# A change to a kernel

A Trainium2 kernel in raw Bass. Each change is traced through the code before it is run; then its result is given, and at the end why.

## The inputs

From the reference program:

~~~python
kernel_name = 'mk_seq_postln_d1_jaxref_r8_e687d2'
_drawn_inputs = setup_inputs
def setup_inputs(seed: int=0):
    np.random.seed(seed)
    _w = jnp.asarray
    def _L0_attn_setup():
        import jax, jax.numpy as jnp
        import numpy as np
        DIM = 128
        HEADS = 16
        HEAD_DIM = DIM // HEADS
        FEAT = 32
        B, N = (4, 512)
        def _elu1(x):
            return jnp.where(x > 0, x + 1.0, jnp.exp(x))
        key = jax.random.key(seed)
        k_x, k_qkv, k_proj, k_wo, k_bo = jax.random.split(key, 5)
        x = jax.random.normal(k_x, (B, N, DIM), dtype=jnp.float32)
        w_qkv = jax.random.normal(k_qkv, (DIM, 3 * DIM), dtype=jnp.float32) * (1.0 / np.sqrt(DIM))
        proj_matrix = jax.random.normal(k_proj, (HEADS, HEAD_DIM, FEAT), dtype=jnp.float32) * (1.0 / np.sqrt(HEAD_DIM))
        w_out = jax.random.normal(k_wo, (DIM, DIM), dtype=jnp.float32) * (1.0 / np.sqrt(DIM))
        b_out = jax.random.normal(k_bo, (DIM,), dtype=jnp.float32) * 0.01
        return {'x': x, 'w_qkv': w_qkv, 'proj_matrix': proj_matrix, 'w_out': w_out, 'b_out': b_out}
    _L0_attn_in = _L0_attn_setup()
    def _L0_ffn_setup():
        import jax, jax.numpy as jnp
        import numpy as np
        B, S, H, F, E = (4, 256, 128, 512, 8)
        key = jax.random.key(seed)
        ks = jax.random.split(key, 8)
        s = 1.0 / np.sqrt(H)
        sf = 1.0 / np.sqrt(F)
        return {'x': jax.random.normal(ks[0], (B, S, H), jnp.float32), 'wr': jax.random.uniform(ks[1], (H, E), jnp.float32, -s, s), 'br': jax.random.uniform(ks[2], (E,), jnp.float32, -s, s), 'w1': jax.random.uniform(ks[3], (E, H, F), jnp.float32, -s, s), 'b1': jax.random.uniform(ks[4], (E, F), jnp.float32, -s, s), 'w2': jax.random.uniform(ks[5], (E, F, H), jnp.float32, -sf, sf), 'b2': jax.random.uniform(ks[6], (E, H), jnp.float32, -sf, sf)}
    _L0_ffn_in = _L0_ffn_setup()
    _d = {'L0_attn_x': _L0_attn_in['x'], 'L0_attn_w_qkv': _L0_attn_in['w_qkv'], 'L0_attn_proj_matrix': _L0_attn_in['proj_matrix'], 'L0_attn_w_out': _L0_attn_in['w_out'], 'L0_attn_b_out': _L0_attn_in['b_out'], 'L0_ffn_wr': _L0_ffn_in['wr'], 'L0_ffn_br': _L0_ffn_in['br'], 'L0_ffn_w1': _L0_ffn_in['w1'], 'L0_ffn_b1': _L0_ffn_in['b1'], 'L0_ffn_w2': _L0_ffn_in['w2'], 'L0_ffn_b2': _L0_ffn_in['b2']}
    _x0 = _d['L0_attn_x']
    _d['L0_attn_x'] = jax.random.normal(jax.random.fold_in(jax.random.key(seed), 1), (4, 1024, 128), dtype=_x0.dtype)
    del _x0
    return _d
def setup_inputs(seed=0):
    import zlib
    import numpy as np
    out = dict(_drawn_inputs(seed))
    spreads = {}
    factors = {'L0_ffn_b1': 3.144}
    for name, (base, spread) in spreads.items():
        noise = np.random.default_rng([zlib.crc32(name.encode()), seed]).standard_normal(out[name].shape)
        drawn = base * np.exp(spread * noise) if base else spread * noise
        out[name] = jnp.asarray(drawn.astype(out[name].dtype))
    for name, factor in factors.items():
        out[name] = (out[name] * factor).astype(out[name].dtype)
    return out
~~~

## The kernel

This version passes the check below. Parts that the changes do not touch are left out, as marked.

~~~python
from contextlib import ExitStack
import concourse.bass as bass
from concourse import mybir
F32 = mybir.dt.float32
F32R = mybir.dt.float32r
BF16 = mybir.dt.bfloat16
I32 = mybir.dt.int32
ALU = mybir.AluOpType
ACT = mybir.ActivationFunctionType
AX = mybir.AxisListType
ENG = mybir.EngineType
P = 128
LN_EPS = 1e-5
DEN_EPS = 1e-8
def build(nc, x, w_qkv, proj, w_out, b_out, wr, br, w1, b1, w2, b2, out):
    B, N, D = x.shape
    H, HD, F = proj.shape
    E, _, FF = w1.shape
    T = B * N // P
    TB = N // P
    GT = 4
    G = T // GT
    NF = H * F
    C = NF // P
    HC = H // C
    CD = HC * HD
    FC = FF // P
    NT = T + E - 1
    CAP = B * N + P
    RW = D + 4
# ... lines 31 to 37 left out
    with ctx:
        def sb(name, shape, dt=F32):
            return ctx.enter_context(nc.sbuf_tensor(name, shape, dt))
        def sem(name):
            return ctx.enter_context(nc.semaphore(name))
        pair = [ctx.enter_context(nc.psum_tensor(f"pair{i}", [P, 1024], F32)) for i in range(3)]
        bank = [pair[i // 2][:, (i % 2) * 512:(i % 2 + 1) * 512] for i in range(6)]
        bank += [ctx.enter_context(nc.psum_tensor(f"bank{i}", [P, 512], F32)) for i in range(6, 8)]
        ident = sb("ident", [P, P])
        before = sb("before", [P, P], BF16)
# ... lines 48 to 70 left out
        WB = 6
# ... lines 72 to 77 left out
        region = sb("region", [P, E])
        region_up = sb("region_up", [P, E])
        x_all = sb("x_all", [P, T, D])
        xT_all = sb("xT_all", [P, 2, T * P], F32R)
        KB = 4
        kfeat = sb("kfeat", [P, KB, NF])
        VB = 2 * GT
# ... lines 85 to 88 left out
        kv_diag = sb("kv_diag", [P, B * 2 * D])
        QB = 4
        XR = 4
        qexp = sb("qexp", [P, QB, 512])
        qfeat = sb("qfeat", [P, 2, C, 512])
# ... lines 94 to 96 left out
        res = sb("res", [P, 2, GT, D])
# ... lines 98 to 100 left out
        rstd = sb("rstd", [P, 2, GT])
        shift = sb("shift", [P, 2, GT])
        x1 = sb("x1", [P, XR, GT, RW])
# ... lines 104 to 111 left out
        next_row = sb("next_row", [P, E])
# ... lines 113 to 117 left out
        tiles_f = sb("tiles_f", [1, E])
        ones_e = sb("ones_e", [1, E])
        first_tiles = sb("first_tiles", [1, E])
        left = sb("left", [1, E])
        kept = sb("kept", [1, E - 1])
        base = sb("base", [1, 1])
        tiles_end = sb("tiles_end", [1, E + 1])
        second_end = sb("second_end", [1, E + 1])
        second_tiles = sb("second_tiles", [1, E])
        both_tiles = sb("both_tiles", [1, E])
        jump = sb("jump", [1, E - 1])
# ... lines 129 to 206 left out
        den_pre = sem("den_pre")
        attn_pre = sem("attn_pre")
        log_ready = sem("log_ready")
        inv_ready = sem("inv_ready")
        newton_ready = sem("newton_ready")
# ... lines 212 to 221 left out
        x1_ready = sem("x1_ready")
# ... lines 223 to 230 left out
        row_ready = sem("row_ready")
        pick_ready = sem("pick_ready")
        next_ready = sem("next_ready")
        dest_ready = sem("dest_ready")
        scattered = [sem(f"scattered{i}") for i in range(XR)]
        tab_step = sem("tab_step")
# ... lines 237 to 254 left out
        TAB_E, TAB_A, TAB_B, TAB_C = 8, 14, 33, 49
        def reach(eng, s, count):
            if not isinstance(count, int) or count > 0:
                eng.wait_ge(s, count)
# ... lines 259 to 267 left out
        def product(out, weights, moving, spans, start=True):
            for w, m in ((0, 0), (0, 1), (1, 0)):
                for to, of in spans:
                    last = nc.tensor.matmul(out[:, to], weights[:, w, :], moving[:, m, of], start=(start and w + m == 0), stop=(w == 1))
# ... lines 272 to 288 left out
        num_bank, den_bank = bank[3], bank[6]
# ... lines 290 to 293 left out
        GA, GB = 4, 6
        NA, NB = [-((E * (P - 1) - g * GT * P) // P) for g in (GA, GB)]
        assert NA < XS < NB < NT and (NT - XS) * RW <= T * D and (NB - XS) * RW <= 2 * GT * D
        BATCHES = [range(0, 6), range(6, 12), range(12, 18), range(18, 22), range(22, 26), range(26, 29), range(29, 32), range(32, 35),
                   range(35, 37)]
        ALONE = BATCHES[-1][-1] + 1
        assert ALONE == NT - 2
        LAST_OF = {tiles[-1]: j for j, tiles in enumerate(BATCHES)}
# ... lines 302 to 309 left out
        assert sorted(t for tiles in NORMALISED_IN.values() for t in tiles) == list(range(ALONE - LAST_ROWS))
# ... lines 311 to 316 left out
        def _(sp):
# ... lines 318 to 343 left out
            def load_rows(t):
                reach(sp, xs_turned, t - XS + 1)
                at = offset(sp, ENG.SP, row_tab, t, E * CAP - P)
                sp.dma_start(row_slot(t), sorted_rows[bass.ds(at, P), :]).then_inc(xs_loaded[t % XS], 16)
            def load_weights(t):
                reach(sp, hid_pre, t - WB + 1)
                at = offset(sp, ENG.SP, e_tab, t, (E - 1) * FF, TAB_E)
# ... lines 351 to 382 left out
        def _(pool):
# ... lines 384 to 426 left out
            g_.iota(pad_rows[:, :, D:D + 1].bitcast(I32), pattern=[[0, PR], [0, 1]], base=NO_TOKEN, channel_multiplier=0).then_inc(pads_ready, 1)
            g_.memset(x1[:, :, :, :], 0.0).then_inc(zeroed, 1)
            def residual_base(g):
                tiles = slice(g * GT, (g + 1) * GT)
                pool.wait_ge(x_turned, (g + 1) * GT)
                g_.tensor_tensor(x_all[:, tiles, :], x_all[:, tiles, :],
                                 bout_sb[:, :].unsqueeze(1).to_broadcast([P, GT, D]), ALU.add).then_inc(xb_done, 1)
            def score_base(g):
                tiles = slice(g * GT, (g + 1) * GT)
                at = g * GT % VB
                pool.wait_ge(v_ready, (g + 1) * GT)
                pool.wait_ge(wout_ready, 2)
                g_.tensor_tensor(x_score[:, tiles, :], vals[:, at:at + GT, D:D + E],
                                 bout_score[:, :].unsqueeze(1).to_broadcast([P, GT, E]), ALU.add).then_inc(xw_ready, 1)
# ... lines 441 to 447 stand in the diff
                if g == 0:
                    pool.wait_ge(zeroed, 9)
                if g >= XR:
                    pool.wait_ge(scattered[ring], 16 * GT * (g // XR))
                g_.iota(x1[:, ring, :, D:D + 1].bitcast(I32), pattern=[[P, GT], [0, 1]], base=g * GT * P,
                        channel_multiplier=1).then_inc(number_ready, 1)
# ... lines 454 to 464 stand in the diff
                if 0 <= s - 4 < G:
                    scatter(s - 4, range(GT))
                if 0 <= s - 2 < G:
                    inverse_deviation(s - 2)
                    token_numbers(s - 2)
            last_token = pool.to_reg(B * N - 1)
            def inverse_deviations(j):
                at = slice(BATCHES[j][0], BATCHES[j][-1] + 1)
                pool.wait_ge(ve3_ready, j + 1)
                g_.tensor_tensor(rstd3[:, at], ve3[:, at], minus_half[:, 0:len(BATCHES[j])], ALU.pow).then_inc(rstd3_ready, 1)
            def store(t):
                pool.wait_ge(y_ready, t + 1)
                g_.indirect_dma_start(out=out_rows, out_offset=bass.IndirectOffsetOnAxis(ap=row_slot(t)[:, D:D + 1].bitcast(I32), axis=0),
                                      in_=row_slot(t)[:, 0:D], in_offset=None, bounds_check=last_token,
                                      oob_is_err=False).then_inc(stored, 16)
            def pair_sum(u):
                n = pair_sums(u)
                pool.wait_ge(k_done, 2 * u + 2)
                reach(pool, ksum_added, n - 1)
                at = 2 * u % KB
                g_.tensor_tensor(ksum[:, n % 2, :], kfeat[:, at, :], kfeat[:, at + 1, :], ALU.add).then_inc(ksum_ready, 1)
            for u in range(UT):
                if summed(u):
                    pair_sum(u)
                if u % 2:
                    score_base(u // 2)
# ... lines 491 to 509 stand in the diff
        @block.tensor
        def _(pe):
            mm = nc.tensor.matmul
            def keep_awake(n):
                for _ in range(n):
                    mm(bank[5][:, :], ones_bf[:, :], share[:, :].to_broadcast([P, 512]), start=True, stop=True)
# ... lines 516 to 519 left out
            for i in range(2):
                nc.tensor.transpose(bank[0][:, i * P:(i + 1) * P], wqkv_sb[:, i * D:(i + 1) * D], ident[:, :]).then_inc(w_turned, 1)
# ... lines 522 to 524 left out
            def feature_weights(i, out):
                mm(out, wT[:, i, :], proj_diag[:, :, :].rearrange("p h f -> p (h f)"), start=True, stop=True).then_inc(w_feat_pre, 1)
# ... lines 527 to 548 left out
            def add_to(a, weights, feats, start, stop):
                for k in range(C):
                    heads = slice(k * CD, (k + 1) * CD)
                    last = mm(kv_bank[heads, a * P:(a + 1) * P], weights(heads), feats[:, k * P:(k + 1) * P],
# ... lines 553 to 567 left out
            def turn_kv(b):
                pe.wait_ge(kvT_kept, b + 1)
                pe.wait_ge(k_done, min((b + 1) * TB + 2, T))
                for a in range(2):
                    last = nc.tensor.transpose(kvT_part[kvT_pair(b)][:, a * P:(a + 1) * P], kvT[:, a * P:(a + 1) * P], ident[:, :])
# ... lines 573 to 596 left out
            for u in range(UT + 3):
# ... lines 598 to 608 left out
                if 0 <= u - 1 < UT:
                    if u == UT:
                        q_chunk(0, 0)
                    add_kv(2 * u - 2)
                    if (u - 1) % UB:
                        add_pair_sum(u - 2)
# ... lines 615 to 632 stand in the diff
            def project(g):
                pe.wait_ge(attnT_ready, g + 1)
                reach(pe, res_ready, g)
                reach(pe, mid_ready, g)
                for i in range(GT):
                    last = mm(o_tiles[:, i // 2, i % 2, :], attnT[:, g % 2, i * P:(i + 1) * P], wout_sb[:, :],
                              start=True, stop=True)
                last.then_inc(out_pre, 1)
            def ranks(g):
                pe.wait_ge(onehot_ready, g + 1)
                reach(pe, next_ready, g)
                reach(pe, row_ready, g)
                if g < G - 3:
                    pe.wait_ge(mid_ready, g + 2)
                mm(rank_slots(g), before[:, :], onehot[:, :, :].rearrange("p i e -> p (i e)"), start=True, stop=False)
                for i in range(GT):
                    last = mm(rank_slots(g)[:, (i + 1) * E:(GT + 1) * E], ones_bf[:, :],
                              onehot[:, i:i + 1, :].to_broadcast([P, GT - i, E]), start=False, stop=(i == GT - 1))
                last.then_inc(rank_pre, 1)
            def group_step(s):
                if 0 < s < G:
                    q_chunk(s, 0)
                    q_chunk(s, 1)
                    q_chunk(s, 2)
# ... lines 657 to 663 stand in the diff
                    ranks(s - 3)
            w_at = {}
            def weights_of(t):
                w_at[t] = offset(pe, ENG.PE, w_tab, t, (E - 1) * WX)
                if t == 0:
                    pe.wait_ge(ffn_in, 16 * (FC + 1))
            def turn(t):
                pe.wait_ge(xs_loaded[t % XS], 16 * (t // XS + 1))
                reach(pe, xsT_ready, t)
                nc.tensor.transpose(xs_bank[:, 0:P], row_slot(t)[:, 0:D], ident[:, :]).then_inc(xs_turned, 1)
            def up(t):
                pe.wait_ge(xsT_ready, t + 1)
                pe.wait_ge(w1_loaded[t % WB], 16 * (t // WB + 1))
                reach(pe, hT_ready, FC * (t - 1))
                for k in range(FC):
                    last = mm(h_bank[t % 2][:, k * P:(k + 1) * P], w1_slot[:, t % WB, k * P:(k + 1) * P], xsT[:, t % 2, :],
                              start=True, stop=True)
                last.then_inc(hid_pre, 1)
            def down(t):
# ... lines 683 to 687 left out
                reach(pe, yx_ready, t - 3)
                for k in range(FC):
                    pe.wait_ge(hT_ready, FC * t + k + 1)
                    last = mm(y_bank[t % 4][:, 0:D], hT[:, t % 2, k * P:(k + 1) * P],
                              w2_sb[:, bass.ds(w_at[t] + k * D, D)], start=(k == 0), stop=(k == FC - 1))
                last.then_inc(y_pre, 1)
            def tile_step(s):
                if s + 2 < NT:
                    turn(s + 2)
                    weights_of(s + 2)
                if s + 1 < NT:
                    up(s + 1)
                down(s)
# ... lines 701 to 734 stand in the diff
            a_ = nc.scalar
            a_.preload_act_table_set("natural_log_exp_and_others")
            act.wait_ge(w_turned, 2)
            a_.copy(wT[:, :, :].rearrange("p a b -> p (a b)"), bank[0][:, 0:2 * P]).then_inc(w_turn_kept, 1)
            act.wait_ge(ident_ready, 1)
            a_.copy(wkv_part[:, 0, NF:NF + D], wqkv_sb[:, 2 * D:3 * D]).then_inc(w_high, 1)
            def high_weights(part, of):
                a_.copy(part[:, 0, 0:NF], of).then_inc(w_high, 1)
            act.wait_ge(w_feat_pre, 1)
            high_weights(wkv_part, bank[2][:, :])
            def keep_xT(g):
                act.wait_ge(x_turned, (g + 1) * GT)
                a_.copy(xT_all[:, 0, g * 512:(g + 1) * 512], xT_bank[:, :]).then_inc(xT_high, 1)
            def exp_keys(t):
                act.wait_ge(kv_pre, t + 1)
                reach(act, k_done, t - 2)
# ... lines 751 to 777 left out
            a_.copy(woutT[:, :], bank[4][:, 0:P]).then_inc(woutT_ready, 1)
# ... lines 779 to 788 left out
                if u % 2 == 0 and u // 2 + 1 < G:
                    keep_xT(u // 2 + 1)
            def inverse(g):
                act.wait_ge(den_pre, g + 1)
                reach(act, rden_ready, g - 1)
# ... lines 794 to 807 stand in the diff
                    exp_q(s, 1)
                if s < G:
                    exp_q(s, 2)
                if 0 <= s - 3 < G:
                    layer_norm(s - 3)
# ... lines 813 to 817 left out
            def keep_rows(t):
                act.wait_ge(xs_turned, t + 1)
                reach(act, hid_pre, t - 1)
                a_.copy(xsT[:, t % 2, :], xs_bank[:, 0:P]).then_inc(xsT_ready, 1)
                w_at[t] = offset(act, ENG.Activation, w_tab, t, (E - 1) * WX)
            def gelu(t):
                if t == 0:
                    act.wait_ge(b1_ready, 1)
                    act.wait_ge(attn_pre, G)
                reach(act, y_pre, t - 1)
                act.wait_ge(hid_pre, t + 1)
                for k in range(FC):
                    a_.activation(hT[:, t % 2, k * P:(k + 1) * P], h_bank[t % 2][:, k * P:(k + 1) * P], ACT.Gelu,
                                  bias=w2_sb[:, bass.ds(w_at[t] + (FF + D + k), 1)]).then_inc(hT_ready, 1)
            def tile_step(s):
                if s + 2 < NT:
                    keep_rows(s + 2)
                if s + 1 < NT:
# ... lines 836 to 856 stand in the diff
                at = slice(tiles[0] - ALONE, tiles[-1] + 1 - ALONE)
                act.wait_ge(mv3_ready, tiles[-1] + 1)
                a_.activation(log3[:, at], mv3[:, tiles[0]:tiles[-1] + 1, 1], ACT.Ln, bias=ln_eps[:, :]).then_inc(log3_ready, 1)
                act.wait_ge(log3_ready, n + 1)
                a_.activation(inv3[:, at], log3[:, at], ACT.Exp, bias=zero[:, :], scale=-0.5).then_inc(inv3_ready, 1)
            inverse_deviation(0, (NT - 2,))
            inverse_deviation(1, (NT - 1,))
        @block.vector
        def _(dve):
# ... lines 866 to 868 left out
            v.tensor_tensor(proj_diag[:, :, :], proj_sb[:, :].unsqueeze(1).to_broadcast([P, H, F]),
                            head_mask[:, :].unsqueeze(2).to_broadcast([P, H, F]), ALU.mult).then_inc(proj_ready, 1)
            dve.wait_ge(w_high, 1)
            v.tensor_tensor(wkv_part[:, 1, NF:NF + D], wqkv_sb[:, 2 * D:3 * D], wkv_part[:, 0, NF:NF + D].bitcast(F32),
                            ALU.subtract).then_inc(w_low, 1)
# ... lines 874 to 926 left out
            def q_features(g, k):
                n = g * C + k
                dve.wait_ge(q_exp, n + 1)
                reach(dve, attn_pre, g - 1)
                v.scalar_tensor_tensor(qfeat[:, g % 2, k, :], q_bank[n % QB][:, :], 1.0, qexp[:, (n + 2) % QB, :],
                                       ALU.max, ALU.min).then_inc(q_done, 1)
            q_features(0, 0)
            q_features(0, 1)
            keep_kv(B - 1)
            def newton_first(g):
                dve.wait_ge(inv_ready, g + 1)
                v.scalar_tensor_tensor(newton[:, :], den_bank[:, :], DEN_EPS, den_inv[:, g % 2, :],
                                       ALU.add, ALU.mult).then_inc(newton_ready, 1)
            def newton_second(g):
                dve.wait_ge(newton_ready, g + 1)
                v.scalar_tensor_tensor(newton[:, :], newton[:, :], 2.0, den_inv[:, g % 2, :],
                                       ALU.subtract, ALU.mult).then_inc(rden_ready, 1)
            def normalise(g):
                dve.wait_ge(rden_ready, g + 1)
                dve.wait_ge(attn_pre, g + 1)
                reach(dve, out_pre, g - 1)
                v.scalar_tensor_tensor(attnT[:, g % 2, :], num_bank[:, :], -1.0, newton[:, :],
                                       ALU.mult, ALU.mult).then_inc(attnT_ready, 1)
# ... lines 950 to 956 stand in the diff
                dve.wait_ge(xw_ready, g + 1)
                v.tensor_tensor(mid_score[:, g % 2, :, :].rearrange("p (a i) d -> p a i d", a=2), o_tiles[:, :, :, D:D + E],
                                x_score[:, g * GT:(g + 1) * GT, :].rearrange("p (a i) d -> p a i d", a=2),
                                ALU.add).then_inc(mid_ready, 1)
            def statistics(g, i):
                dve.wait_ge(res_ready, g + 1)
                v.bn_stats(stats[:, i, :], res[:, g % 2, i, :]).then_inc(stats_ready, 1)
            def moments(g, i):
                dve.wait_ge(stats_ready, GT * g + i + 1)
                v.bn_aggr(mean_var[:, g % 2, i, :], stats[:, i, :]).then_inc(mv_ready, 1)
            def add_epsilon(g):
                dve.wait_ge(mv_ready, GT * (g + 1))
                v.tensor_scalar(var_eps[:, g % 2, :], mean_var[:, g % 2, :, 1], LN_EPS, None, ALU.add).then_inc(ve_ready, 1)
# ... lines 970 to 976 stand in the diff
                par = g % 2
                dve.wait_ge(rstd_ready, g + 1)
                dve.wait_ge(mid_ready, g + 1)
                v.tensor_tensor(scaled[:, :, :], mid_score[:, par, :, :], rstd[:, par, :].unsqueeze(2).to_broadcast([P, GT, E]),
                                ALU.mult).then_inc(scaled_ready, 1)
            def bias_scores(g):
                dve.wait_ge(scaled_ready, g + 1)
                v.tensor_tensor(score[:, :, :], scaled[:, :, :],
                                br_sb[:, :].unsqueeze(1).to_broadcast([P, GT, E]), ALU.add).then_inc(score_ready, 1)
            def best_score(g):
                dve.wait_ge(score_ready, g + 1)
                v.tensor_reduce(top[:, :], score[:, :, :], AX.X, ALU.max).then_inc(top_ready, 1)
            def is_best(g):
                dve.wait_ge(top_ready, g + 1)
                v.tensor_tensor(is_top[:, :, :], score[:, :, :], top[:, :].unsqueeze(2).to_broadcast([P, GT, E]),
                                ALU.is_equal).then_inc(is_top_ready, 1)
            def count_best(g):
                dve.wait_ge(is_top_ready, g + 1)
                v.tensor_tensor_scan(tops_so_far[:, :, :].rearrange("p i e -> p (i e)"),
                                     same_tile[:, :, :].rearrange("p i e -> p (i e)"),
                                     is_top[:, :, :].rearrange("p i e -> p (i e)"), 0.0, ALU.mult, ALU.add).then_inc(tops_counted, 1)
            def choose(g):
                dve.wait_ge(tops_counted, g + 1)
                reach(dve, rank_pre, g)
                v.scalar_tensor_tensor(onehot[:, 0:GT, :], tops_so_far[:, :, :], 1.0, is_top[:, :, :],
                                       ALU.is_equal, ALU.mult).then_inc(onehot_ready, 1)
            def counts(g):
                return rank_slots(g).rearrange("p (i e) -> p i e", e=E)
            def row_numbers(g):
                dve.wait_ge(rank_pre, g + 1)
                reach(dve, next_ready, g)
                v.tensor_tensor(row_of[:, :, :], counts(g)[:, 0:GT, :], next_row[:, :].unsqueeze(1).to_broadcast([P, GT, E]),
                                ALU.add).then_inc(row_ready, 1)
            def next_rows(g):
                dve.wait_ge(row_ready, g + 1)
                v.tensor_tensor(next_row[:, :], counts(g)[:, GT, :], next_row[:, :], ALU.add).then_inc(next_ready, 1)
            def pick_rows(g):
                v.tensor_tensor(row_pick[:, :, :], row_of[:, :, :], onehot[:, 0:GT, :], ALU.mult).then_inc(pick_ready, 1)
            def rows(g):
# ... lines 1016 to 1067 left out
            done = [0]
            def tab():
                if done[0]:
                    dve.wait_ge(tab_step, done[0])
                done[0] += 1
                return v
            def used_rows(start):
                tab().tensor_tensor(used_i[:, :], next_row[0:1, :], start[0:1, :], ALU.subtract).then_inc(tab_step, 1)
            def used_tiles():
                tab().tensor_scalar(tiles_i[:, :], used_i[:, :], P.bit_length() - 1, None, ALU.arith_shift_right).then_inc(tab_step, 1)
            def tiles_as_floats():
                tab().tensor_copy(tiles_f[:, :], tiles_i[:, :]).then_inc(tab_step, 1)
            def ends_passed(ends, tiles, n):
                tab().tensor_tensor(past[:, tiles, :], tile_no[:, tiles].unsqueeze(2).to_broadcast([1, n, E - 1]),
                                    ends[:, 1:E].unsqueeze(1).to_broadcast([1, n, E - 1]), ALU.is_ge).then_inc(tab_step, 1)
            def experts_of(tiles):
                tab().tensor_reduce(t_expert[:, tiles], past[:, tiles, :], AX.X, ALU.add).then_inc(tab_step, 1)
            def jumps_of(tiles, n):
                tab().tensor_tensor(past_jump[:, tiles, :], past[:, tiles, :],
                                    jump[:, :].unsqueeze(1).to_broadcast([1, n, E - 1]), ALU.mult).then_inc(tab_step, 1)
            def sum_jumps(tiles):
                tab().tensor_reduce(t_jump[:, tiles], past_jump[:, tiles, :], AX.X, ALU.add).then_inc(tab_step, 1)
# ... lines 1090 to 1094 left out
            def add_bias(t):
                row = row_slot(t)[:, 0:D]
                dve.wait_ge(xs_turned, t + 1)
                v.tensor_tensor(row, row, w2_sb[:, bass.ds(w_at[t] + FF, D)], ALU.add).then_inc(xb3_ready, 1)
            def add_row(t):
                row = row_slot(t)[:, 0:D]
                dve.wait_ge(xb3_ready, t + 1)
                dve.wait_ge(y_pre, t + 1)
                v.tensor_tensor(row, y_bank[t % 4][:, 0:D], row, ALU.add).then_inc(yx_ready, 1)
            def row_statistics(t):
                dve.wait_ge(yx_ready, t + 1)
                v.bn_stats(stats3[:, :], row_slot(t)[:, 0:D]).then_inc(stats3_ready, 1)
            def row_moments(t):
                dve.wait_ge(stats3_ready, t + 1)
                v.bn_aggr(mv3[:, t, :], stats3[:, :]).then_inc(mv3_ready, 1)
            def add_row_epsilon(t):
                tiles = BATCHES[LAST_OF[t]]
                at = slice(tiles[0], t + 1)
                dve.wait_ge(mv3_ready, t + 1)
                v.tensor_scalar(ve3[:, at], mv3[:, at, 1], LN_EPS, None, ALU.add).then_inc(ve3_ready, 1)
# ... lines 1115 to 1118 left out
            def normalise_tiles(s):
                for t in NORMALISED_IN.get(s, ()):
                    normalise_tile(t, BATCH_OF[t])
            def weights_of(t):
                if t == 0:
                    dve.wait_ge(ffn_in, 16 * (FC + 1))
                if t < NT:
                    w_at[t] = offset(dve, ENG.DVE, w_tab, t, (E - 1) * WX)
            def tile_step(s):
# ... lines 1128 to 1138 left out
            first, second, rest = slice(0, NA), slice(NA, NB), slice(NB, NT)
# ... lines 1140 to 1148 left out
            q_features(6, 3)
            tab().tensor_tensor_scan(tiles_end[:, 1:E + 1], ones_e[:, :], tiles_f[:, :], 0.0, ALU.mult, ALU.add).then_inc(tab_step, 1)
            bias_scores(4)
            q_features(7, 0)
            tab().tensor_scalar(tiles_end[:, :], tiles_end[:, :], float(NA), None, ALU.min).then_inc(tab_step, 1)
            best_score(4)
            q_features(7, 1)
            ends_passed(tiles_end, first, NA)
            is_best(4)
            q_features(7, 2)
            experts_of(first)
            count_best(4)
            first_weights_of(first)
            assert done[0] == TAB_E
            add_x(5)
            tab().tensor_tensor(first_tiles[:, :], tiles_end[:, 1:E + 1], tiles_end[:, 0:E], ALU.subtract).then_inc(tab_step, 1)
# ... lines 1165 to 1309 stand in the diff
                at = slice(tiles[0] - ALONE, tiles[-1] + 1 - ALONE)
                v.scalar_tensor_tensor(var_inv[:, at], mv3[:, tiles[0]:tiles[-1] + 1, 1], LN_EPS, inv3[:, at],
                                       ALU.add, ALU.mult).then_inc(root_step, 1)
            def root_second(n, tiles):
                dve.wait_ge(root_step, 3 * n + 1)
                at = slice(tiles[0] - ALONE, tiles[-1] + 1 - ALONE)
                v.scalar_tensor_tensor(half_less[:, at], var_inv[:, at], -0.5, inv3[:, at], ALU.mult, ALU.mult).then_inc(root_step, 1)
            def root_third(n, tiles):
                dve.wait_ge(root_step, 3 * n + 2)
                at = slice(tiles[0] - ALONE, tiles[-1] + 1 - ALONE)
                v.scalar_tensor_tensor(rstd3[:, tiles[0]:tiles[-1] + 1], half_less[:, at], 1.5, inv3[:, at],
                                       ALU.add, ALU.mult).then_inc(root_step, 1)
            def normalise_alone(t, n):
                row = row_slot(t)[:, 0:D]
                dve.wait_ge(root_step, 3 * n + 3)
                v.tensor_scalar(row, row, mv3[:, t, 0:1], rstd3[:, t:t + 1], ALU.subtract, ALU.mult).then_inc(y_ready, 1)
            last = len(BATCHES) - 1
# ... lines 1327 to 1365 left out
~~~

## The check

Each version is built for the chip and then run in the instruction-level simulator with its race detector on. The run must end, and the outputs must be finite and agree with the reference within bounds. A version can fail by a data race, a semaphore race, a deadlock, NaN or inf, wrong values, a read of memory that it has not written, or a refusal by the build. The simulator fills memory that was never written with NaN and refuses most reads of bytes that still belong to an earlier tile.

## Change 1, to the kernel above

~~~diff
--- before.py
+++ after.py
@@ -441,7 +441,7 @@
             def inverse_deviation(g):
                 par = g % 2
                 pool.wait_ge(ve_ready, g + 1)
-                reach(pool, x1_ready, g - 1)
+                reach(pool, x1_ready, GT * (g - 1))
                 g_.tensor_tensor(rstd[:, par, :], var_eps[:, par, :], minus_half[:, 0:GT], ALU.pow).then_inc(rstd_ready, 1)
             def token_numbers(g):
                 ring = g % XR
@@ -454,11 +454,11 @@
             def scatter(g, tiles):
                 ring = g % XR
                 pool.wait_ge(dest_ready, g + 1)
-                pool.wait_ge(x1_ready, g + 1)
                 pool.wait_ge(number_ready, g + 1)
                 if g == 0:
                     pool.wait_ge(prefilled, 16 * NPF)
                 for i in tiles:
+                    pool.wait_ge(x1_ready, GT * g + i + 1)
                     g_.indirect_dma_start(out=sorted_rows, out_offset=bass.IndirectOffsetOnAxis(ap=dest[:, ring, i:i + 1], axis=0),
                                           in_=x1[:, ring, i, :], in_offset=None).then_inc(scattered[ring], 16)
             def group_step(s):
@@ -491,19 +491,24 @@
             pool.wait_ge(const_in, 16 * 2)
             for g in range(G):
                 residual_base(g)
-            for s in range(G):
+            for s in range(G - 1):
                 group_step(s)
-            scatter(G - 4, range(GT))
+            scatter(G - 5, range(GT))
+            token_numbers(G - 3)
+            scatter(G - 4, (0,))
+            inverse_deviation(G - 3)
+            scatter(G - 4, (1, 2, 3))
+            inverse_deviation(G - 2)
             token_numbers(G - 2)
-            inverse_deviation(G - 2)
-            scatter(G - 3, range(0, 2))
+            scatter(G - 3, range(GT))
+            inverse_deviation(G - 1)
             token_numbers(G - 1)
-            inverse_deviation(G - 1)
-            scatter(G - 3, range(2, GT))
             scatter(G - 2, range(GT))
-            scatter(G - 1, range(GT))
             inverse_deviations(0)
-            for t in range(NT):
+            for t in range(GT):
+                scatter(G - 1, (t,))
+                store(t)
+            for t in range(GT, NT):
                 if t in POWER_BEFORE:
                     inverse_deviations(POWER_BEFORE[t])
                 store(t)
@@ -615,18 +620,21 @@
                     if u == UT:
                         q_chunk(0, 1)
                     add_kv(2 * u - 1)
-            def attend(g):
+            def attend_half(g, a, out, done):
                 b = g * GT // TB
+                for k in range(C):
+                    heads = slice(k * CD, (k + 1) * CD)
+                    at = (b * 2 + a) * D + k * CD
+                    last = mm(out[heads, :], kv_diag[:, at:at + CD], qfeat[:, g % 2, k, :], start=True, stop=True, skip_group_check=True)
+                last.then_inc(done, 1)
+            def denominators(g):
                 pe.wait_ge(q_done, C * (g + 1))
                 pe.wait_ge(kv_kept, B)
+                reach(pe, newton_ready, g)
+                attend_half(g, 1, den_bank, den_pre)
+            def numerators(g):
                 reach(pe, attnT_ready, g)
-                for a, done in ((1, den_pre), (0, attn_pre)):
-                    for k in range(C):
-                        heads = slice(k * CD, (k + 1) * CD)
-                        at = (b * 2 + a) * D + k * CD
-                        last = mm((den_bank, num_bank)[a == 0][heads, :], kv_diag[:, at:at + CD], qfeat[:, g % 2, k, :],
-                                  start=True, stop=True, skip_group_check=True)
-                    last.then_inc(done, 1)
+                attend_half(g, 0, num_bank, attn_pre)
             def stay_awake(n, out):
                 for _ in range(n):
                     mm(out, ones_bf[:, :], share[:, :].to_broadcast([P, 512]), start=True, stop=True)
@@ -657,7 +665,8 @@
                 if 0 <= s - 2 < G:
                     project(s - 2)
                 if 0 <= s - 1 < G:
-                    attend(s - 1)
+                    denominators(s - 1)
+                    numerators(s - 1)
                 if s < G:
                     q_chunk(s, 3)
                 if 0 <= s - 3 < G:
@@ -701,34 +710,39 @@
             for s in range(G):
                 group_step(s)
             pe.wait_ge(q_done, C * (G - 1) + 2)
-            stay_awake(12, bank[0])
+            stay_awake(3, bank[0])
+            denominators(G - 1)
+            stay_awake(3, bank[0])
             project(G - 2)
-            attend(G - 1)
-            ranks(G - 3)
-            stay_awake(3, bank[2])
+            numerators(G - 1)
             turn(0)
             weights_of(0)
-            stay_awake(6, bank[2])
-            up(0)
+            stay_awake(2, bank[2])
             turn(1)
             weights_of(1)
-            stay_awake(6, bank[2])
-            project(G - 1)
+            up(0)
             up(1)
             turn(2)
             weights_of(2)
+            project(G - 1)
             down(0)
-            ranks(G - 2)
+            ranks(G - 3)
             up(2)
             turn(3)
             weights_of(3)
             down(1)
-            ranks(G - 1)
             up(3)
             turn(4)
             weights_of(4)
             down(2)
-            for s in range(3, NT):
+            ranks(G - 2)
+            for s in range(3, 7):
+                up(s + 1)
+                turn(s + 2)
+                weights_of(s + 2)
+                down(s)
+            ranks(G - 1)
+            for s in range(7, NT):
                 tile_step(s)
         @block.scalar
         def _(act):
@@ -794,14 +808,13 @@
                 a_.activation(den_inv[:, g % 2, :], den_bank[:, :], ACT.Ln, bias=den_eps[:, :]).then_inc(log_ready, 1)
                 act.wait_ge(log_ready, g + 1)
                 a_.activation(den_inv[:, g % 2, :], den_inv[:, g % 2, :], ACT.Exp, bias=zero[:, :], scale=-1.0).then_inc(inv_ready, 1)
-            def layer_norm(g):
+            def layer_norm(g, tiles=range(GT)):
                 par = g % 2
                 act.wait_ge(shift_ready, g + 1)
                 act.wait_ge(number_ready, g + 1)
-                for i in range(GT):
-                    last = a_.activation(x1[:, g % XR, i, 0:D], res[:, par, i, :], ACT.Identity,
-                                         bias=shift[:, par, i:i + 1], scale=rstd[:, par, i:i + 1])
-                last.then_inc(x1_ready, 1)
+                for i in tiles:
+                    a_.activation(x1[:, g % XR, i, 0:D], res[:, par, i, :], ACT.Identity,
+                                  bias=shift[:, par, i:i + 1], scale=rstd[:, par, i:i + 1]).then_inc(x1_ready, 1)
             def group_step(s):
                 if 0 < s < G:
                     exp_q(s, 0)
@@ -836,21 +849,24 @@
                     gelu(s + 1)
             for s in range(G):
                 group_step(s)
-            layer_norm(G - 3)
             inverse(G - 1)
+            a_.preload_act_table_set("gelu_and_others")
             keep_rows(0)
-            a_.preload_act_table_set("gelu_and_others")
+            keep_rows(1)
             gelu(0)
-            keep_rows(1)
-            layer_norm(G - 2)
+            keep_rows(2)
+            layer_norm(G - 3, (0, 1))
             gelu(1)
-            keep_rows(2)
+            keep_rows(3)
+            layer_norm(G - 3, (2, 3))
             gelu(2)
-            keep_rows(3)
-            layer_norm(G - 1)
+            keep_rows(4)
             gelu(3)
-            keep_rows(4)
-            for s in range(3, NT):
+            layer_norm(G - 2, (0,))
+            for s in range(3, 10):
+                tile_step(s)
+                layer_norm(G - 2 + (s - 2) // GT, ((s - 2) % GT,))
+            for s in range(10, NT):
                 tile_step(s)
             a_.preload_act_table_set("natural_log_exp_and_others")
             def inverse_deviation(n, tiles):
@@ -950,7 +966,7 @@
             def add_x(g):
                 dve.wait_ge(out_pre, g + 1)
                 dve.wait_ge(xb_done, g + 1)
-                reach(dve, x1_ready, g - 1)
+                reach(dve, x1_ready, GT * (g - 1))
                 v.tensor_tensor(res[:, g % 2, :, :].rearrange("p (a i) d -> p a i d", a=2), o_tiles[:, :, :, 0:D],
                                 x_all[:, g * GT:(g + 1) * GT, :].rearrange("p (a i) d -> p a i d", a=2), ALU.add).then_inc(res_ready, 1)
             def add_x_score(g):
@@ -970,7 +986,7 @@
             def shift_of(g):
                 par = g % 2
                 dve.wait_ge(rstd_ready, g + 1)
-                reach(dve, x1_ready, g - 1)
+                reach(dve, x1_ready, GT * (g - 1))
                 v.scalar_tensor_tensor(shift[:, par, :], mean_var[:, par, :, 0], -1.0, rstd[:, par, :],
                                        ALU.mult, ALU.mult).then_inc(shift_ready, 1)
             def scale_scores(g):
@@ -1165,145 +1181,177 @@
             choose(4)
             add_x_score(5)
             tab().tensor_scalar(jump[:, :], first_tiles[:, 0:E - 1], -float(P), float(CAP), ALU.mult, ALU.add).then_inc(tab_step, 1)
-            statistics(5, 0)
+            newton_first(6)
             jumps_of(first, NA)
-            statistics(5, 1)
+            q_features(7, 3)
             sum_jumps(first)
-            statistics(5, 2)
+            row_numbers(4)
+            newton_second(6)
             tab().scalar_tensor_tensor(row_tab[:, first], tile_no[:, first], float(P), t_jump[:, first], ALU.mult, ALU.add
                                        ).then_inc(tab_step, 1)
-            statistics(5, 3)
+            next_rows(4)
             offsets_of(first)
             assert done[0] == TAB_A
+            normalise(6)
+            pick_rows(4)
+            statistics(5, 0)
+            rows(4)
+            statistics(5, 1)
+            statistics(5, 2)
+            statistics(5, 3)
             for i in range(GT):
                 moments(5, i)
-            row_numbers(4)
             add_epsilon(5)
-            next_rows(4)
-            pick_rows(4)
-            newton_first(6)
-            rows(4)
-            newton_second(6)
+            newton_first(7)
+            add_x(6)
+            newton_second(7)
+            add_x_score(6)
+            normalise(7)
+            shift_of(5)
             scale_scores(5)
-            normalise(6)
-            shift_of(5)
-            q_features(7, 3)
+            statistics(6, 0)
             bias_scores(5)
-            add_x(6)
+            statistics(6, 1)
             best_score(5)
-            add_x_score(6)
+            statistics(6, 2)
             is_best(5)
-            statistics(6, 0)
+            statistics(6, 3)
             count_best(5)
-            statistics(6, 1)
+            moments(6, 0)
             choose(5)
-            statistics(6, 2)
-            statistics(6, 3)
-            for i in range(GT):
+            for i in range(1, GT):
                 moments(6, i)
             add_epsilon(6)
-            newton_first(7)
+            weights_of(0)
+            add_bias(0)
+            weights_of(1)
             row_numbers(5)
-            newton_second(7)
+            add_bias(1)
             next_rows(5)
             pick_rows(5)
-            normalise(7)
+            used_rows(region)
             rows(5)
+            used_tiles()
             shift_of(6)
-            used_rows(region)
+            tiles_as_floats()
             scale_scores(6)
-            used_tiles()
+            tab().tensor_tensor(left[:, :], tiles_f[:, :], first_tiles[:, :], ALU.subtract).then_inc(tab_step, 1)
+            add_x(7)
             bias_scores(6)
-            tiles_as_floats()
+            add_x_score(7)
+            tab().tensor_tensor_scan(second_end[:, 1:E + 1], ones_e[:, :], left[:, :], float(NA), ALU.mult, ALU.add).then_inc(tab_step, 1)
             best_score(6)
-            tab().tensor_tensor(left[:, :], tiles_f[:, :], first_tiles[:, :], ALU.subtract).then_inc(tab_step, 1)
+            statistics(7, 0)
+            tab().tensor_scalar(second_end[:, :], second_end[:, :], float(NB), None, ALU.min).then_inc(tab_step, 1)
             is_best(6)
-            add_x(7)
+            statistics(7, 1)
+            ends_passed(second_end, second, NB - NA)
             count_best(6)
-            add_x_score(7)
+            statistics(7, 2)
+            tab().tensor_tensor(second_tiles[:, :], second_end[:, 1:E + 1], second_end[:, 0:E], ALU.subtract).then_inc(tab_step, 1)
             choose(6)
-            statistics(7, 0)
-            tab().tensor_tensor_scan(second_end[:, 1:E + 1], ones_e[:, :], left[:, :], float(NA), ALU.mult, ALU.add).then_inc(tab_step, 1)
-            statistics(7, 1)
-            tab().tensor_scalar(second_end[:, :], second_end[:, :], float(NB), None, ALU.min).then_inc(tab_step, 1)
-            statistics(7, 2)
             statistics(7, 3)
-            for i in range(GT):
-                moments(7, i)
-            row_numbers(6)
+            tab().tensor_tensor(both_tiles[:, :], first_tiles[:, :], second_tiles[:, :], ALU.add).then_inc(tab_step, 1)
+            moments(7, 0)
+            moments(7, 1)
+            tab().tensor_tensor(kept[:, :], both_tiles[:, 0:E - 1], first_tiles[:, 1:E], ALU.subtract).then_inc(tab_step, 1)
+            moments(7, 2)
+            moments(7, 3)
+            tab().tensor_scalar(jump[:, :], kept[:, :], -float(P), float(CAP), ALU.mult, ALU.add).then_inc(tab_step, 1)
+            add_row(0)
             add_epsilon(7)
-            next_rows(6)
-            pick_rows(6)
-            ends_passed(second_end, second, NB - NA)
-            rows(6)
-            tab().tensor_tensor(second_tiles[:, :], second_end[:, 1:E + 1], second_end[:, 0:E], ALU.subtract).then_inc(tab_step, 1)
-            weights_of(0)
-            shift_of(7)
-            scale_scores(7)
-            tab().tensor_tensor(both_tiles[:, :], first_tiles[:, :], second_tiles[:, :], ALU.add).then_inc(tab_step, 1)
-            bias_scores(7)
-            tab().tensor_tensor(kept[:, :], both_tiles[:, 0:E - 1], first_tiles[:, 1:E], ALU.subtract).then_inc(tab_step, 1)
-            best_score(7)
-            tab().tensor_scalar(jump[:, :], kept[:, :], -float(P), float(CAP), ALU.mult, ALU.add).then_inc(tab_step, 1)
-            is_best(7)
             jumps_of(second, NB - NA)
-            count_best(7)
+            row_statistics(0)
             sum_jumps(second)
-            choose(7)
             tab().tensor_scalar(base[:, :], first_tiles[:, 0:1], -float(NA), float(P), ALU.add, ALU.mult).then_inc(tab_step, 1)
+            row_moments(0)
             tab().scalar_tensor_tensor(t_row[:, second], tile_no[:, second], float(P), t_jump[:, second], ALU.mult, ALU.add
                                        ).then_inc(tab_step, 1)
-            row_numbers(7)
+            add_row(1)
             tab().tensor_scalar(row_tab[:, second], t_row[:, second], base[:, :], None, ALU.add).then_inc(tab_step, 1)
-            next_rows(7)
-            pick_rows(7)
+            row_statistics(1)
             experts_of(second)
-            rows(7)
+            row_moments(1)
             first_weights_of(second)
             offsets_of(second)
             assert done[0] == TAB_B
-            weights_of(1)
-            add_bias(0)
-            used_rows(region_up)
-            add_row(0)
-            used_tiles()
-            row_statistics(0)
-            tiles_as_floats()
-            row_moments(0)
-            tab().tensor_tensor(left[:, :], tiles_f[:, :], both_tiles[:, :], ALU.subtract).then_inc(tab_step, 1)
-            add_bias(1)
-            tab().tensor_tensor_scan(tiles_end[:, 1:E + 1], ones_e[:, :], left[:, :], float(NB), ALU.mult, ALU.add).then_inc(tab_step, 1)
-            add_row(1)
-            tab().tensor_tensor(kept[:, :], tiles_f[:, 0:E - 1], both_tiles[:, 1:E], ALU.subtract).then_inc(tab_step, 1)
-            row_statistics(1)
-            tab().tensor_scalar(jump[:, :], kept[:, :], -float(P), float(CAP), ALU.mult, ALU.add).then_inc(tab_step, 1)
-            row_moments(1)
+            row_numbers(6)
             weights_of(2)
             add_bias(2)
-            ends_passed(tiles_end, rest, NT - NB)
+            next_rows(6)
             add_row(2)
-            jumps_of(rest, NT - NB)
+            pick_rows(6)
             row_statistics(2)
-            sum_jumps(rest)
-            row_moments(2)
-            tab().tensor_scalar(base[:, :], both_tiles[:, 0:1], -float(NB), float(P), ALU.add, ALU.mult).then_inc(tab_step, 1)
+            rows(6)
             weights_of(3)
             add_bias(3)
+            shift_of(7)
+            row_moments(2)
+            scale_scores(7)
+            add_row(3)
+            bias_scores(7)
+            row_statistics(3)
+            best_score(7)
+            row_moments(3)
+            is_best(7)
+            weights_of(4)
+            add_bias(4)
+            count_best(7)
+            add_row(4)
+            choose(7)
+            row_statistics(4)
+            row_moments(4)
+            weights_of(5)
+            add_bias(5)
+            add_row(5)
+            row_statistics(5)
+            row_moments(5)
+            add_row_epsilon(5)
+            weights_of(6)
+            add_bias(6)
+            weights_of(7)
+            row_numbers(7)
+            add_row(6)
+            next_rows(7)
+            add_bias(7)
+            pick_rows(7)
+            used_rows(region_up)
+            row_statistics(6)
+            rows(7)
+            used_tiles()
+            row_moments(6)
+            tiles_as_floats()
+            normalise_tiles(6)
+            tab().tensor_tensor(left[:, :], tiles_f[:, :], both_tiles[:, :], ALU.subtract).then_inc(tab_step, 1)
+            weights_of(8)
+            add_row(7)
+            tab().tensor_tensor_scan(tiles_end[:, 1:E + 1], ones_e[:, :], left[:, :], float(NB), ALU.mult, ALU.add).then_inc(tab_step, 1)
+            add_bias(8)
+            tab().tensor_tensor(kept[:, :], tiles_f[:, 0:E - 1], both_tiles[:, 1:E], ALU.subtract).then_inc(tab_step, 1)
+            row_statistics(7)
+            tab().tensor_scalar(jump[:, :], kept[:, :], -float(P), float(CAP), ALU.mult, ALU.add).then_inc(tab_step, 1)
+            row_moments(7)
+            ends_passed(tiles_end, rest, NT - NB)
+            normalise_tiles(7)
+            jumps_of(rest, NT - NB)
+            weights_of(9)
+            add_row(8)
+            sum_jumps(rest)
+            add_bias(9)
+            tab().tensor_scalar(base[:, :], both_tiles[:, 0:1], -float(NB), float(P), ALU.add, ALU.mult).then_inc(tab_step, 1)
+            row_statistics(8)
             tab().scalar_tensor_tensor(t_row[:, rest], tile_no[:, rest], float(P), t_jump[:, rest], ALU.mult, ALU.add
                                        ).then_inc(tab_step, 1)
-            add_row(3)
+            row_moments(8)
             tab().tensor_scalar(row_tab[:, rest], t_row[:, rest], base[:, :], next_row[0:1, E - 1:E], ALU.add, ALU.min
                                 ).then_inc(tab_step, 1)
-            row_statistics(3)
+            normalise_tiles(8)
             experts_of(rest)
-            row_moments(3)
             first_weights_of(rest)
             offsets_of(rest)
             assert done[0] == TAB_C
-            weights_of(4)
-            add_bias(4)
-            weights_of(5)
-            for s in range(4, ALONE):
+            weights_of(10)
+            for s in range(9, ALONE):
                 tile_step(s)
             def root_first(n, tiles):
                 dve.wait_ge(inv3_ready, n + 1)
~~~

### Trace

1. The diff in order.
 - `inverse_deviation`: its x1_ready target becomes GT*(g-1).
 - `scatter`: one x1_ready wait per tile.
 - Pool tail: groups 3 to 7 re-ordered, with scatter(7) interleaved with stores 0-3.
 - `attend` is split into `denominators` (den_bank = bank[6], new wait newton_ready) and `numerators` (num_bank = bank[3], attnT_ready).
 - PE tail: fewer stay_awake calls, with up(1), project(7) and ranks(5..7) moved.
 - `layer_norm`: per-tile x1_ready increments. The ACT tail is split.
 - `add_x`, `shift_of`: new x1_ready targets.
 - DVE tail: attention, router, table (tab_step) and FFN row work interleaved anew up to tile 8.

2. Constants: T = 32, G = 8, GT = 4, C = 4, NT = 39, ALONE = 37. NA = -((1016-2048)//128) = 9 and NB = -((1016-3072)//128) = 17.

3. x1_ready counts. group_step normalises groups 0-4 (20 increments). Then come (5: 0,1), (5: 2,3) and (6: 0). For s = 3..9 the index is 6+(s-2)//4, (s-2)%4: s=3 gives 6,1; s=5 gives 6,3; s=6 gives 7,0; s=9 gives 7,3. The total is 32, in tile order. scatter(g, i) waits 4g+i+1, so scatter(7, 3) waits 32. add_x(7) waits 24, after layer_norm(5) released res[1]. The counts agree.

4. Ring buffers. token_numbers(5) waits scattered[1] >= 64, token_numbers(6) scattered[2] >= 64, token_numbers(7) scattered[3] >= 64. Each precedes its group's scatter, so `x1[:, ring]` is not overwritten early, and each ring semaphore holds one group in flight. var_eps[1] is rewritten by add_epsilon(7) after shift_of(5) waited rstd_ready 6. Closed.

5. Split attention. denominators(g) overwrites den_bank after newton_ready g, so newton_first(g-1) has read it; that step itself waited inv_ready, which covers ACT's read. numerators(g) waits attnT_ready g, which covers normalise(g-1). qfeat is released by attn_pre, signalled after both halves. Closed.

6. Can the first PE tail stall? denominators(7) needs q_done 32 and newton_ready 7. DVE reaches newton_first(6) and then q_features(7, 3), whose chunk follows numerators(6). ranks(4) needs mid_ready 6, given by add_x_score(5). project(6) needs attnT_ready 7, given by normalise(6). inverse(7) gets den_pre 8, and newton_first(7) gets inv_ready 8. numerators(7) needs attnT_ready 7. No cycle.

7. PE from turn(0). turn(1) needs xsT_ready 1 from keep_rows(0). up(1) needs xsT_ready 2 from keep_rows(1), which ACT issues before gelu(0). project(7) needs attnT_ready 8, res_ready 7 and mid_ready 7, all before add_bias(0) on DVE. ranks(5) follows down(0) and needs onehot_ready 6, given by choose(5), so row_numbers(5) proceeds. ranks(6), after down(2), needs choose(6), behind add_x(7), which needs x1_ready 24. ACT gives that before gelu(2). ranks(7), after down(6), needs choose(7), behind add_row(4), which needs y_pre 5. No printed cycle.

8. Does up(1) before project(7) hit a bank still being read? Formerly project(7)'s attnT_ready wait stood before up(1). The assignments of h_bank, y_bank, xs_bank and rank_slots are left out, so this is not decided here.

9. DVE tile work. add_bias runs 0..9 and add_row 0..8. stats3 is overwritten only after the matching row_moments. add_row_epsilon(5) ends batch 0. The loop resumes at s = 9 with weights_of(10) and add_bias(9) done, the same lead as before at s = 4. NORMALISED_IN is left out; keys 4 and 5 are no longer looked up in it, and whether it holds them cannot be checked.

10. Table inputs. The second region must see next_row after group 5 and before group 6; used_rows(region) stands after next_rows(5) and before next_rows(6). The third stands after next_rows(7). In program order the values are right. Is the read also ordered by a wait?

11. The writer is `v.tensor_tensor(next_row[:, :], counts(g)[:, GT, :], next_row[:, :], ALU.add).then_inc(next_ready, 1)`. The new sequence is next_rows(5), pick_rows(5), used_rows(region). The reader is `tab().tensor_tensor(used_i[:, :], next_row[0:1, :], start[0:1, :], ALU.subtract)`. tab() waits only tab_step >= done[0], here TAB_A = 14, reached by offsets_of(first) long before next_rows(5). pick_rows contains no wait. So no wait after next_rows(5) covers next_ready 6 or any later DVE increment.

12. Did the old order have such a wait? It had next_rows(5), pick_rows(5), normalise(7), rows(5), shift_of(6), used_rows(region). normalise(7)'s waits, rden_ready 8, attn_pre 8 and out_pre 6, do not cover next_rows(5), since newton_second(7) came earlier. rows(5) consumes row_pick, so it needs pick_ready; its body is left out. shift_of(6) waits rstd_ready 7, from Pool after ve_ready 7, an increment also older than next_rows(5). The likely cover was the wait in rows(5) on pick_rows(5), which completes after next_rows(5). The change puts used_rows before rows.

13. The third region repeats it: next_rows(7), add_bias(7), pick_rows(7), used_rows(region_up), row_statistics(6), rows(7). add_bias(7) waits xs_turned 8, a PE increment at turn(7), which does not depend on next_rows(7). The tab_step wait is TAB_B = 33, also older.

14. Is DVE queue order enough? The Trainium skill's VectorE page says the DRAIN does not make a same-engine read-after-write safe and that a semaphore is needed. It also reports that one intervening DVE op removed the staleness it measured; pick_rows(5) is such an op, so silicon may return right values. That is a timing observation, not an ordering. The kernel waits across long gaps too: scale_scores waits mid_ready, and row_numbers waits next_ready. A detector that asks for a semaphore would report the read of next_row[0:1, :].

15. Other moved reads. `left` reads tiles_f and first_tiles, both through the tab chain. row_numbers(6) waits next_ready 6. pick_rows(g) reads row_of after next_rows waited row_ready g+1. The final row_tab read of next_row comes after rows(7). These close.

16. Forecast: counts, buffers and cross-engine order hold on the printed lines. The fault met first is the unordered DVE write and read of next_row at used_rows(region), repeated at used_rows(region_up). It stands on every schedule, since no wait covers it, and a data race report is expected. The remaining doubt is whether the detector accepts an intervening DVE instruction; hidden banks and NORMALISED_IN rank below.

Verdict before the run: it fails with a data race (chance of passing: 30 in 100).

### Result

The version failed with a data race.

~~~text
RaceCondition: Single-core race (core 0)
READ(next_row) without proper synchronization with prior op WRITE(next_row) which is DVE instruction #283, but this READ is only synchronized with DVE instructions through #281.
Prior Instruction I-6577 : DVE TensorTensor wait:S[row_ready]>=6 out=[dt.float32@next_row_set:[[8, 128], [1, 8]]] in=[dt.float32@bank7_set+416:[[512, 128], [1, 8]], dt.float32@next_row_set:[[8, 128], [1, 8]]] op=AluOpType.add  update:S[next_ready]++1
Current Instruction I-6580 : DVE TensorTensor wait:S[tab_step]>=14 out=[dt.int32@used_i_set:[[8, 1], [1, 8]]] in=[dt.float32@next_row_set:[[8, 1], [1, 8]], dt.float32@region_set:[[8, 1], [1, 8]]] op=AluOpType.subtract  update:S[tab_step]++1
~~~

## Trying a fix

Step 11 found this fault: the write I-6577 is `next_rows(5)` and the read I-6580 is `used_rows(region)`, ordered only through DVE #281, short of #283. Step 13's repeat needs mending too. Waits for next_ready 6 and 8 at the calls keep the new order.

~~~diff
--- before.py
+++ after.py
@@ -1230,4 +1230,5 @@
             next_rows(5)
             pick_rows(5)
+            dve.wait_ge(next_ready, 6)
             used_rows(region)
             rows(5)
@@ -1316,4 +1317,5 @@
             add_bias(7)
             pick_rows(7)
+            dve.wait_ge(next_ready, 8)
             used_rows(region_up)
             row_statistics(6)
~~~

Each wait names the increment of the `next_rows` call just ahead, so the read follows the completed write. Both increments are already queued on the same engine, so neither wait can close a cycle. The second wait also covers the later `row_tab` read of `next_row`. What remains is what the early stop hid: the left-out bank assignments behind `up(1)` before `project(7)`, the waits in `down`, and whether `NORMALISED_IN` holds keys 4 and 5. Chance of passing: 74 in 100.

The patched version passed the check.

The pass confirms that a wait on `next_ready` closes the reported read and that, with both waits in, no other fault is left in the simulator; the patched version was not run on a chip. It cures the fault: each wait names the write that is read, and the new order stays. It gives up only starting `used_rows` before `next_rows` has completed. The wait for 8 was not tested alone. By the printed lines a wait on a later increment, `pick_ready` 6 and 8, would also cover both reads.

## Why change 1 failed

The rule comes from the message: on DVE, a read of what an earlier DVE instruction wrote needs a wait or an explicit drain that covers the write. The Trainium skill's VectorE page agrees that its DRAIN does not make a read-after-write safe.

The kernel before the change had `rows(5)` ahead of `used_rows(region)`. Its body is left out; likely it waits `pick_ready`, incremented by `pick_rows(5)`, which completes after `next_rows(5)`.

On the chip (not run), the VectorE page measured the stale read gone with one intervening DVE op, and `pick_rows(5)` stands between. By that measurement only the checker objects, though it is an observation, not a guarantee.

The trace in hindsight. Step 11 decided it: it named the writer, the reader and the stale `tab_step` count. The counts in steps 2 and 3 that bear on the order hold: NA 9, NB 17 and the 32 `x1_ready` increments.

Step 12's cover by `rows(5)` rests on a left-out body. Steps 8 and 9 left `h_bank`, `y_bank` and NORMALISED_IN open; the patched version changes neither the PE order nor the tile sequence, so its pass closes both for the simulator. Step 16's doubt about an intervening instruction is settled: the checker does not accept it. The second site, step 13's `used_rows(region_up)`, has its own wait in the patched version; no run reported it.

To carry over. When DVE instructions are re-interleaved and one chain waits only on its own semaphore, as `tab_step` here, check for each value it takes from another chain that some wait issued after the write covers that write.
